# Reordered bias-add, expert-loop prologue and routing matmuls in the gated attention and mixture-of-experts block

A Trainium2 kernel in raw Bass, reviewed for correctness before it was run.

## The reference

~~~python
import numpy as np
import jax
import jax.numpy as jnp
def _softmax(x, axis=-1):
    return jax.nn.softmax(x, axis=axis)
def _gelu(x):
    return jax.nn.gelu(x, approximate=True)
def _silu(x):
    return jax.nn.silu(x)
def _sigmoid(x):
    return jax.nn.sigmoid(x)
def _layernorm(x, axis=-1, eps=1e-05):
    m = jnp.mean(x, axis=axis, keepdims=True)
    v = jnp.var(x, axis=axis, keepdims=True)
    return (x - m) / jnp.sqrt(v + eps)
def _scatter_add(tgt, idx, src, axis=0):
    return tgt.at[idx].add(src)
def _segment_sum(src, seg, n):
    return jax.ops.segment_sum(src, seg, n)
kernel_name = 'mk_flamingo_gated_d1_seqx_r8_bcef39'
def setup_inputs(seed: int=0):
    np.random.seed(seed)
    _w = jnp.asarray
    def _rec_inputs():
        import jax
        import jax.numpy as jnp
        _rk = jax.random.key(seed)
        x = 0.0001212 + 1 * jax.random.normal(jax.random.fold_in(_rk, 1), (8, 128, 128), jnp.float32)
        _lenS = 128 - jax.random.randint(jax.random.fold_in(_rk, 7), (8,), 0, max(1, 128 // 4) + 1, jnp.int32)
        _lenS2 = 128 - jax.random.randint(jax.random.fold_in(_rk, 8), (8,), 0, max(1, 128 // 4) + 1, jnp.int32)
        _ctx_1024P = jax.random.normal(jax.random.fold_in(_rk, 11), (8, 16, 128), jnp.float32)
        _ctx_1024c = jax.random.dirichlet(jax.random.fold_in(_rk, 511), 0.3 * jnp.ones((16,), jnp.float32), (8, 128))
        _ctx_1024t = jnp.einsum('bsk,bkd->bsd', _ctx_1024c, _ctx_1024P)
        _ctx_1024t = _ctx_1024t * jax.lax.rsqrt(jnp.mean(jnp.square(_ctx_1024t)) + 1e-12) * 0.953939
        ctx_1024 = -0.000125008 + 0.999885 * (_ctx_1024t + 0.3 * jax.random.normal(jax.random.fold_in(_rk, 611), (8, 128, 128), jnp.float32))
        _g = jax.random.normal(jax.random.fold_in(_rk, 9001), (2, 1), jnp.float32)
        _g = jnp.sign(_g) * jnp.maximum(jnp.abs(_g), 1.0) + (_g == 0) * 1.0
        g_xattn = _g[0]
        g_ffn = _g[1]
        return (x, ctx_1024, g_xattn, g_ffn)
    x, ctx_1024, g_xattn, g_ffn = _rec_inputs()
    def _L0_xattn_setup():
        import jax, jax.numpy as jnp
        import numpy as np
        B, L, D_MODEL, N_HEADS = (4, 1024, 128, 16)
        D_DEPTH = D_MODEL // N_HEADS
        def _split_heads(x):
            b, l, _ = x.shape
            return x.reshape(b, l, N_HEADS, D_DEPTH).transpose(0, 2, 1, 3)
        def _combine_heads(x):
            b, _, l, _ = x.shape
            return x.transpose(0, 2, 1, 3).reshape(b, l, D_MODEL)
        key = jax.random.key(seed)
        ks = jax.random.split(key, 8)
        s = 1.0 / np.sqrt(D_MODEL)
        return {'v': jax.random.normal(ks[0], (B, L, D_MODEL), dtype=jnp.float32), 'k': jax.random.normal(ks[1], (B, L, D_MODEL), dtype=jnp.float32), 'q': jax.random.normal(ks[2], (B, L, D_MODEL), dtype=jnp.float32), 'wq_w': jax.random.normal(ks[3], (D_MODEL, D_MODEL), dtype=jnp.float32) * s, 'wq_b': jnp.zeros((D_MODEL,), jnp.float32), 'wk_w': jax.random.normal(ks[4], (D_MODEL, D_MODEL), dtype=jnp.float32) * s, 'wk_b': jnp.zeros((D_MODEL,), jnp.float32), 'wv_w': jax.random.normal(ks[5], (D_MODEL, D_MODEL), dtype=jnp.float32) * s, 'wv_b': jnp.zeros((D_MODEL,), jnp.float32), 'wc_w': jax.random.normal(ks[6], (D_MODEL, D_MODEL), dtype=jnp.float32) * s, 'wc_b': jnp.zeros((D_MODEL,), jnp.float32)}
    _L0_xattn_all = _L0_xattn_setup()
    _L0_xattn_in = {k: v for k, v in _L0_xattn_all.items() if k in ('wq_w', 'wq_b', 'wk_w', 'wk_b', 'wv_w', 'wv_b', 'wc_w', 'wc_b')}
    del _L0_xattn_all
    def _L0_ffn_setup():
        import jax, jax.numpy as jnp
        import numpy as np
        B, S, D, E, F = (2, 256, 128, 8, 512)
        key = jax.random.key(seed)
        ks = jax.random.split(key, 4)
        return {'hidden_states': jax.random.normal(ks[0], (B, S, D), dtype=jnp.float32), 'Wr': jax.random.normal(ks[1], (D, E), dtype=jnp.float32) * (1.0 / np.sqrt(D)), 'W1': jax.random.normal(ks[2], (E, D, F), dtype=jnp.float32) * (1.0 / np.sqrt(D)), 'b1': jnp.zeros((E, F), dtype=jnp.float32), 'W2': jax.random.normal(ks[3], (E, F, D), dtype=jnp.float32) * (1.0 / np.sqrt(F)), 'b2': jnp.zeros((E, D), dtype=jnp.float32)}
    _L0_ffn_all = _L0_ffn_setup()
    _L0_ffn_in = {k: v for k, v in _L0_ffn_all.items() if k in ('Wr', 'W1', 'b1', 'W2', 'b2')}
    del _L0_ffn_all
    return {'x': x, 'ctx_1024': ctx_1024, 'g_xattn': g_xattn, 'g_ffn': g_ffn, 'L0_xattn_wq_w': _L0_xattn_in['wq_w'], 'L0_xattn_wq_b': _L0_xattn_in['wq_b'], 'L0_xattn_wk_w': _L0_xattn_in['wk_w'], 'L0_xattn_wk_b': _L0_xattn_in['wk_b'], 'L0_xattn_wv_w': _L0_xattn_in['wv_w'], 'L0_xattn_wv_b': _L0_xattn_in['wv_b'], 'L0_xattn_wc_w': _L0_xattn_in['wc_w'], 'L0_xattn_wc_b': _L0_xattn_in['wc_b'], 'L0_ffn_Wr': _L0_ffn_in['Wr'], 'L0_ffn_W1': _L0_ffn_in['W1'], 'L0_ffn_b1': _L0_ffn_in['b1'], 'L0_ffn_W2': _L0_ffn_in['W2'], 'L0_ffn_b2': _L0_ffn_in['b2']}
def reference(x, ctx_1024, g_xattn, g_ffn, L0_xattn_wq_w, L0_xattn_wq_b, L0_xattn_wk_w, L0_xattn_wk_b, L0_xattn_wv_w, L0_xattn_wv_b, L0_xattn_wc_w, L0_xattn_wc_b, L0_ffn_Wr, L0_ffn_W1, L0_ffn_b1, L0_ffn_W2, L0_ffn_b2):
    import jax
    import jax.numpy as jnp
    def _L0_xattn_ref(v, k, q, wq_w, wq_b, wk_w, wk_b, wv_w, wv_b, wc_w, wc_b):
        import jax, jax.numpy as jnp
        import numpy as np
        B, L, D_MODEL, N_HEADS = (4, 1024, 128, 16)
        D_DEPTH = D_MODEL // N_HEADS
        def _split_heads(x):
            b, l, _ = x.shape
            return x.reshape(b, l, N_HEADS, D_DEPTH).transpose(0, 2, 1, 3)
        def _combine_heads(x):
            b, _, l, _ = x.shape
            return x.transpose(0, 2, 1, 3).reshape(b, l, D_MODEL)
        q_heads = jax.nn.elu(_split_heads(q @ wq_w + wq_b)) + 1.0
        k_heads = jax.nn.elu(_split_heads(k @ wk_w + wk_b)) + 1.0
        v_heads = _split_heads(v @ wv_w + wv_b)
        k_cumsum = jnp.cumsum(k_heads, axis=1)
        attn_free = q_heads * (k_heads / k_cumsum) * v_heads
        return _combine_heads(attn_free) @ wc_w + wc_b
    def _L0_ffn_ref(hidden_states, Wr, W1, b1, W2, b2):
        import jax, jax.numpy as jnp
        import numpy as np
        B, S, D, E, F = (2, 256, 128, 8, 512)
        b, s, d = hidden_states.shape
        e = Wr.shape[1]
        x = hidden_states.reshape(b * s, d)
        router_logits = x @ Wr
        router_probs = jax.nn.softmax(router_logits, axis=-1)
        expert_idx = jnp.argmax(router_probs, axis=-1)
        p_max = jnp.max(router_probs, axis=-1, keepdims=True)
        def expert_mlp(w1, bb1, w2, bb2):
            h = jax.nn.gelu(x @ w1 + bb1, approximate=False)
            return h @ w2 + bb2
        outs = jax.vmap(expert_mlp)(W1, b1, W2, b2)
        onehot = jax.nn.one_hot(expert_idx, e, dtype=x.dtype)
        next_states = jnp.einsum('te,etd->td', onehot, outs)
        out = p_max * next_states
        return out.reshape(b, s, d)
    x = x + jnp.tanh(g_xattn[0]) * _L0_xattn_ref(ctx_1024, ctx_1024, _layernorm(x, axis=-1), L0_xattn_wq_w, L0_xattn_wq_b, L0_xattn_wk_w, L0_xattn_wk_b, L0_xattn_wv_w, L0_xattn_wv_b, L0_xattn_wc_w, L0_xattn_wc_b)
    x = x + jnp.tanh(g_ffn[0]) * _L0_ffn_ref(_layernorm(x, axis=-1), L0_ffn_Wr, L0_ffn_W1, L0_ffn_b1, L0_ffn_W2, L0_ffn_b2)
    return x
_drawn_inputs = setup_inputs
def setup_inputs(seed=0):
    import zlib
    import numpy as np
    out = dict(_drawn_inputs(seed))
    spreads = {'L0_xattn_wq_b': (0.0, 0.27),
     'L0_xattn_wk_b': (0.0, 0.34),
     'L0_xattn_wv_b': (0.0, 0.1),
     'L0_xattn_wc_b': (0.0, 0.1),
     'L0_ffn_b1': (0.0, 0.345),
     'L0_ffn_b2': (0.0, 0.1)}
    factors = {}
    for name, (base, spread) in spreads.items():
        noise = np.random.default_rng([zlib.crc32(name.encode()), seed]).standard_normal(out[name].shape)
        drawn = base * np.exp(spread * noise) if base else spread * noise
        out[name] = jnp.asarray(drawn.astype(out[name].dtype))
    for name, factor in factors.items():
        out[name] = (out[name] * factor).astype(out[name].dtype)
    return out
~~~

## The kernel before

This version passed the check below.

~~~python
from contextlib import ExitStack
import concourse.bass as bass
from concourse import mybir
ALU = mybir.AluOpType
ACT = mybir.ActivationFunctionType
F32 = mybir.dt.float32
BF16 = mybir.dt.bfloat16
I32 = mybir.dt.int32
U32 = mybir.dt.uint32
AX_X = mybir.AxisListType.X
P = 128
HEADS = 16
EPS = 1e-5
NO_TOKEN = 65535
def gated_block_kernel(nc, x, ctx, kq_params, vcr_params, w1, w2, b2, out):
    B, S, D = x.shape
    E, _, F = w1.shape
    T = B * S
    NT = T // P
    NH = 2
    TH = NT // NH
    W = TH * P
    FC = F // P
    BLOCKS = (T + E * (P - 1)) // P
    RING = 3
    G = BLOCKS // RING
    PACKS = [(0, 1), (1, RING)] + [(RING * g, RING * (g + 1)) for g in range(1, G)]
    WARM, WARM_START = 4, 7
    AHEAD = 2 * RING
    MU, RS, GATE, ID, ROW = D, D + 1, D + 2, D + 3, D + 4
    assert S == P and D == P and W == 512 and F == 512 and BLOCKS == G * RING and E == 8
    x_rows = x.rearrange("b p d -> p b d")
    ctx_rows = ctx.rearrange("b p d -> p b d")
    out_rows = out.rearrange("b p d -> (b p) d")
    NONE = E * T
    SLOTS = NONE + P
    COPIES = 5
    assert SLOTS % (P * COPIES) == 0
    slots = nc.dram_tensor("slots", (SLOTS, ROW), F32).ap()
    with ExitStack() as stack:
        def sb(name, shape, dt=F32):
            return stack.enter_context(nc.sbuf_tensor(name, shape, dt))
        def sem(name):
            return stack.enter_context(nc.semaphore(name))
        x_sb = sb("x_sb", [P, NT, D])
        c_sb = sb("c_sb", [P, NT, D])
        kq_sb = sb("kq_sb", [P, 2 * D + 4])
        wk_sb, wq_sb = kq_sb[:, 0:D], kq_sb[:, D:2 * D]
        bk_sb, bq_sb, g_sb = kq_sb[:, 2 * D:2 * D + 1], kq_sb[:, 2 * D + 1:2 * D + 2], kq_sb[:, 2 * D + 2:2 * D + 4]
        vcr_sb = sb("vcr_sb", [P, 3 * D + E + 1 + E * FC])
        wv_sb, wc_sb, wr_sb = vcr_sb[:, 0:D], vcr_sb[:, D:2 * D], vcr_sb[:, 2 * D:2 * D + E]
        bv_sb, bc_sb = vcr_sb[:, 2 * D + E:2 * D + E + 1], vcr_sb[:, 2 * D + E + 1:3 * D + E + 1]
        b1_sb = vcr_sb[:, 3 * D + E + 1:].rearrange("p (e c) -> p e c", c=FC)
        b2_sb = sb("b2_sb", [P, E, D])
        w2_sb = [sb(f"w2_sb{c}", [P, E, D]) for c in range(FC)]
        diff = sb("diff", [P, P])
        ident = sb("ident", [P, P])
        diff_i = sb("diff_i", [P, P], I32)
        centre = sb("centre", [P, P])
        depth_diff = sb("depth_diff", [P, P], I32)
        same_depth = sb("same_depth", [P, P])
        minus_half = sb("minus_half", [P, TH])
        head_sum = sb("head_sum", [P, P])
        before = sb("before", [P, P], BF16)
        ones = sb("ones", [P, P], BF16)
        rev = sb("rev", [P, E])
        ediff = sb("ediff", [P, E, E])
        not_later = sb("not_later", [P, E, E])
        first_slot = sb("first_slot", [P, BLOCKS])
        expert_slot = sb("expert_slot", [1, TH, E], BF16)
        no_rows = sb("no_rows", [P, SLOTS // P // COPIES * ROW], U32)
        stats = sb("stats", [P, NT, 6])
        mv = sb("mv", [P, NT, 2])
        xn = sb("xn", [P, NT, D])
        tg = sb("tg", [P, 2])
        xb = sb("xb", [P, NT, D])
        cT, xnT, kexp, krelu, qexp, qrelu, kf, qf, inv, v, vk, vqk, attn = (
            sb(n, [P, T]) for n in ("cT", "xnT", "kexp", "krelu", "qexp", "qrelu", "kf", "qf", "inv", "v", "vk", "vqk", "attn"))
        gated_bc = sb("gated_bc", [P, D])
        rows = sb("rows", [P, NT, ROW])
        stats2 = sb("stats2", [P, NT, 6])
        x1T = sb("x1T", [P, T])
        wr_centred = sb("wr_centred", [P, E])
        below_scaled = sb("below_scaled", [P, NT, E])
        top = sb("top", [P, NT])
        below = sb("below", [P, NT, E])
        expo = sb("expo", [P, NT, E])
        total = sb("total", [P, NT])
        pmax = sb("pmax", [P, NT])
        hit = sb("hit", [P, NT, E])
        score = sb("score", [P, NT, E])
        best = sb("best", [P, NT])
        onehot = sb("onehot", [P, NT, E], BF16)
        padded = sb("padded", [P, E], I32)
        room = sb("room", [P, E], I32)
        eprod = sb("eprod", [P, E, E])
        stop_of = sb("stop_of", [P, E])
        passed = sb("passed", [P, BLOCKS, E])
        eb_f = sb("eb_f", [P, BLOCKS])
        eb = sb("eb", [1, BLOCKS], I32)
        placed = sb("placed", [P, NT, E])
        pos_f = sb("pos_f", [P, NT])
        room_before = sb("room_before", [1, BLOCKS, E])
        used_before = sb("used_before", [1, BLOCKS])
        slot_sum = sb("slot_sum", [1, BLOCKS])
        start_f = sb("start_f", [1, BLOCKS])
        start = sb("start", [1, BLOCKS], I32)
        pos = sb("pos", [P, NT], I32)
        slot_rows = sb("slot_rows", [P, BLOCKS, ROW])
        sx = sb("sx", [P, BLOCKS, D])
        sxT = sb("sxT", [P, BLOCKS, P])
        w1_sb = sb("w1_sb", [P, RING, F])
        hid = sb("hid", [P, RING, FC, P])
        gelu_warm = sb("gelu_warm", [P, 1])
        xb2 = sb("xb2", [P, RING, D])
        res = sb("res", [P, BLOCKS, D])
        ps = [stack.enter_context(nc.psum_tensor(f"ps{i}", [P, 512], F32)) for i in range(8)]
        x_in = [sem(f"x_in{h}") for h in range(NH)]
        c_in = [sem(f"c_in{h}") for h in range(NH)]
        kq_in, vcr_in, b2_in, w2_in = sem("kq_in"), sem("vcr_in"), sem("b2_in"), sem("w2_in")
        slots_cleared, slots_written = sem("slots_cleared"), sem("slots_written")
        rows_in = [sem(f"rows_in{p}") for p in range(len(PACKS))]
        w1_in = [sem(f"w1_in{u}") for u in range(RING)]
        stored = sem("stored")
        diff_made, ident_made, masks_made, ones_made, norow_made, ids_made, iotas_made = (
            sem(n) for n in ("diff_made", "ident_made", "masks_made", "ones_made", "norow_made", "ids_made", "iotas_made"))
        half_made, eps_done, eps2_done = sem("half_made"), sem("eps_done"), sem("eps2_done")
        inv_done, gbc_done = sem("inv_done"), sem("gbc_done")
        centre_made, wrc_ps, wrc_done = sem("centre_made"), sem("wrc_ps"), sem("wrc_done")
        x1T_ps, x1T_done, scaled_done, v_done, vk_done, vqk_done = (
            sem(n) for n in ("x1T_ps", "x1T_done", "scaled_done", "v_done", "vk_done", "vqk_done"))
        xn_done = sem("xn_done")
        depth_made, earlier_made = sem("depth_made"), sem("earlier_made")
        (st_done, mv_done, rstd_done, cT_ps, cT_done, xnT_ps, xnT_done, k_ps, q_ps, v_ps, sum_ps,
         k_act, q_act, kf_done, qf_done, attn_done, tg_done, xb_done, y_ps, x1_done) = (
            sem(n) for n in ("st_done", "mv_done", "rstd_done", "cT_ps", "cT_done", "xnT_ps", "xnT_done",
                             "k_ps", "q_ps", "v_ps", "sum_ps", "k_act", "q_act", "kf_done", "qf_done",
                             "attn_done", "tg_done", "xb_done", "y_ps", "x1_done"))
        (st2_done, mv2_done, rstd2_done, logit_ps, top_done, below_done,
         expo_done, total_done, pmax_done, gate_done, hit_done, score_done, best_done, onehot_done, count_ps,
         route_step, eb_done, place_done, pos_done) = (
            sem(n) for n in ("st2_done", "mv2_done", "rstd2_done", "logit_ps",
                             "top_done", "below_done", "expo_done", "total_done", "pmax_done",
                             "gate_done", "hit_done", "score_done", "best_done", "onehot_done", "count_ps",
                             "route_step", "eb_done", "place_done", "pos_done"))
        rank_ps, start_done, eslot_made, sx_done, sxT_ps, sxT_done, h_ps, hid_done, e_ps, xb2_done, res_done = (
            sem(n) for n in ("rank_ps", "start_done", "eslot_made", "sx_done", "sxT_ps", "sxT_done", "h_ps", "hid_done", "e_ps", "xb2_done", "res_done"))
        def pack_of(b):
            return next(p for p, (a, z) in enumerate(PACKS) if a <= b < z)
        block = stack.enter_context(nc.Block())
        @block.sync
        def _(sp):
            for h in range(NH):
                t = slice(h * TH, (h + 1) * TH)
                sp.dma_start(c_sb[:, t, :], ctx_rows[:, t, :]).then_inc(c_in[h], 16)
                sp.dma_start(x_sb[:, t, :], x_rows[:, t, :]).then_inc(x_in[h], 16)
            sp.dma_start(vcr_sb[:], vcr_params).then_inc(vcr_in, 16)
            sp.wait_ge(norow_made, 1)
            sp.dma_start(slots.rearrange("(p c b) r -> p c (b r)", p=P, c=COPIES),
                         no_rows[:].bitcast(F32).unsqueeze(1).broadcast_to([P, COPIES, SLOTS // P // COPIES * ROW]))\
              .then_inc(slots_cleared, 16)
            for c in range(FC):
                sp.dma_start(w2_sb[c][:], w2[:, c * P:(c + 1) * P, :].rearrange("e p d -> p e d")).then_inc(w2_in, 16)
            sp.dma_start(b2_sb[:], b2.unsqueeze(0).broadcast_to([P, E, D])).then_inc(b2_in, 16)
            def load_w1(b, u, used):
                e = sp.value_load(eb[0:1, bass.ds(b, 1)], min_val=0, max_val=E - 1)
                if used is not None:
                    sp.wait_ge(h_ps, used)
                sp.dma_start(w1_sb[:, u, :], w1[bass.ds(e, 1), :, :].rearrange("o d f -> d (o f)")).then_inc(w1_in[u], 16)
            sp.wait_ge(eb_done, 1)
            for u in range(RING):
                load_w1(u, u, None)
            sp.wait_ge(start_done, 1)
            firsts = [sp.value_load(start[0:1, b:b + 1], min_val=0, max_val=NONE) for b in range(AHEAD)]
            sp.wait_ge(slots_written, 16 * NT)
            for b in range(AHEAD):
                sp.dma_start(slot_rows[:, b, :], slots[bass.ds(firsts[b], P), :]).then_inc(rows_in[pack_of(b)], 16)
            with sp.Fori(1, G) as i:
                for u in range(RING):
                    load_w1(RING * i + u, u, RING * i + u - (RING - 1))
        @block.gpsimd
        def _(pool):
            pool.iota(diff[:], [[1, P]], base=P, channel_multiplier=-1,
                      allow_small_or_imprecise_dtypes=True).then_inc(diff_made, 1)
            pool.memset(minus_half[:], -0.5).then_inc(half_made, 1)
            pool.memset(no_rows[:], NO_TOKEN).then_inc(norow_made, 1)
            pool.iota(rows[:, :, ID].bitcast(I32), [[P, NT]], base=0, channel_multiplier=1).then_inc(ids_made, 1)
            def rstd(h, var, var_done, eps_done, done):
                pool.wait_ge(var_done, (h + 1) * TH)
                pool.tensor_scalar(var, var, EPS, None, ALU.add).then_inc(eps_done, 1)
                pool.wait_ge(eps_done, h + 1)
                pool.tensor_tensor(var, var, minus_half[:], ALU.pow).then_inc(done, 1)
            pool.iota(rev[:], [[-1, E]], base=E, channel_multiplier=0,
                      allow_small_or_imprecise_dtypes=True).then_inc(iotas_made, 1)
            pool.iota(ediff[:], [[1, E], [-1, E]], base=0, channel_multiplier=0,
                      allow_small_or_imprecise_dtypes=True).then_inc(iotas_made, 1)
            pool.iota(first_slot[:], [[P, BLOCKS]], base=0, channel_multiplier=0,
                      allow_small_or_imprecise_dtypes=True).then_inc(iotas_made, 1)
            pool.iota(expert_slot[:], [[0, TH], [T, E]], base=0, channel_multiplier=0,
                      allow_small_or_imprecise_dtypes=True).then_inc(eslot_made, 1)
            pool.wait_ge(half_made, 1)
            for h in range(NH):
                rstd(h, mv[:, h * TH:(h + 1) * TH, 1], mv_done, eps_done, rstd_done)
            def v_times_k(h):
                s = slice(h * W, (h + 1) * W)
                pool.wait_ge(v_done, h + 1)
                pool.wait_ge(kf_done, h + 1)
                pool.tensor_tensor(vk[:, s], v[:, s], kf[:, s], ALU.mult).then_inc(vk_done, 1)
            def times_q(h):
                s = slice(h * W, (h + 1) * W)
                pool.wait_ge(vk_done, h + 1)
                pool.wait_ge(qf_done, h + 1)
                pool.tensor_tensor(vqk[:, s], vk[:, s], qf[:, s], ALU.mult).then_inc(vqk_done, 1)
            def residual_base(h):
                ts = slice(h * TH, (h + 1) * TH)
                pool.tensor_tensor(xb[:, ts, :], x_sb[:, ts, :], gated_bc[:].unsqueeze(1).broadcast_to([P, TH, D]),
                                   ALU.add).then_inc(xb_done, 1)
            v_times_k(0)
            v_times_k(1)
            pool.wait_ge(tg_done, 1)
            pool.tensor_scalar(gated_bc[:], bc_sb, tg[:, 0:1], None, ALU.mult).then_inc(gbc_done, 1)
            pool.wait_ge(gbc_done, 1)
            residual_base(0)
            times_q(0)
            times_q(1)
            residual_base(1)
            for h in range(NH):
                rstd(h, rows[:, h * TH:(h + 1) * TH, RS], mv2_done, eps2_done, rstd2_done)
            pool.wait_ge(slots_cleared, 16)
            pool.wait_ge(ids_made, 1)
            for t in range(NT):
                if t % TH == 0:
                    pool.wait_ge(gate_done, t // TH + 1)
                    pool.wait_ge(pos_done, t // TH + 1)
                pool.indirect_dma_start(
                    out=slots, out_offset=bass.IndirectOffsetOnAxis(ap=pos[:, t:t + 1].bitcast(U32), axis=0),
                    in_=rows[:, t, :], in_offset=None).then_inc(slots_written, 16)
            pool.wait_ge(start_done, 1)
            pool.wait_ge(slots_written, 16 * NT)
            for b in range(AHEAD, BLOCKS):
                first = pool.value_load(start[0:1, b:b + 1], min_val=0, max_val=NONE)
                pool.dma_start(slot_rows[:, b, :], slots[bass.ds(first, P), :]).then_inc(rows_in[pack_of(b)], 16)
            for b in range(BLOCKS):
                pool.wait_ge(res_done, b + 1)
                pool.indirect_dma_start(
                    out=out_rows,
                    out_offset=bass.IndirectOffsetOnAxis(ap=slot_rows[:, b, ID:ID + 1].bitcast(U32), axis=0),
                    in_=res[:, b, :], in_offset=None, bounds_check=T - 1, oob_is_err=False).then_inc(stored, 16)
            pool.wait_ge(stored, 16 * BLOCKS)
        @block.scalar
        def _(act):
            act.dma_start(kq_sb[:], kq_params).then_inc(kq_in, 16)
            def copy_ct(h):
                act.wait_ge(cT_ps, h + 1)
                act.activation(cT[:, h * W:(h + 1) * W], ps[4 * h][:], ACT.Copy).then_inc(cT_done, 1)
            def elu_parts(h, ready, bank, exp, relu, bias, done):
                s = slice(h * W, (h + 1) * W)
                act.wait_ge(ready, h + 1)
                act.activation(exp[:, s], bank[:], ACT.Exp, bias=bias).then_inc(done, 1)
                act.activation(relu[:, s], bank[:], ACT.Relu, bias=bias).then_inc(done, 1)
            def copy_xnt(h):
                act.wait_ge(xnT_ps, h + 1)
                act.activation(xnT[:, h * W:(h + 1) * W], ps[4 * h + 1][:], ACT.Copy).then_inc(xnT_done, 1)
            act.wait_ge(kq_in, 16)
            act.activation(tg[:], g_sb, ACT.Tanh).then_inc(tg_done, 1)
            def value(h):
                act.wait_ge(v_ps, h + 1)
                act.activation(v[:, h * W:(h + 1) * W], ps[4 * h + 1][:], ACT.Identity, bias=bv_sb).then_inc(v_done, 1)
            copy_ct(0)
            elu_parts(0, k_ps, ps[2], kexp, krelu, bk_sb, k_act)
            copy_ct(1)
            act.wait_ge(vcr_in, 16)
            value(0)
            elu_parts(1, k_ps, ps[6], kexp, krelu, bk_sb, k_act)
            act.wait_ge(wrc_ps, 1)
            act.activation(wr_centred[:], ps[7][:, 0:E], ACT.Copy).then_inc(wrc_done, 1)
            copy_xnt(0)
            value(1)
            copy_xnt(1)
            elu_parts(0, q_ps, ps[3], qexp, qrelu, bq_sb, q_act)
            elu_parts(1, q_ps, ps[7], qexp, qrelu, bq_sb, q_act)
            def copy_x1t(h):
                act.wait_ge(x1T_ps, h + 1)
                act.activation(x1T[:, h * W:(h + 1) * W], ps[4 * h + 3][:], ACT.Copy).then_inc(x1T_done, 1)
            def exp_below(h):
                ts = slice(h * TH, (h + 1) * TH)
                act.wait_ge(scaled_done, h + 1)
                act.activation(expo[:, ts, :], below_scaled[:, ts, :], ACT.Exp).then_inc(expo_done, 1)
            copy_x1t(0)
            copy_x1t(1)
            exp_below(0)
            exp_below(1)
            act.wait_ge(expo_done, NH)
            act.activation(gelu_warm[:], expo[:, 0, 0:1], ACT.Gelu)
            def copy_sxt(p):
                a, z = PACKS[p]
                act.wait_ge(sxT_ps, p + 1)
                act.activation(sxT[:, a:z, :],
                               ps[6 + p % 2][:, 0:(z - a) * P].rearrange("p (b s) -> p b s", s=P),
                               ACT.Copy).then_inc(sxT_done, 1)
            def gelu(b, u, read):
                e = act.value_load(eb[0:1, bass.ds(b, 1)], min_val=0, max_val=E - 1)
                if read is not None:
                    act.wait_ge(e_ps, read)
                act.wait_ge(h_ps, b + 1)
                for c in range(FC):
                    last = act.activation(hid[:, u, c, :], ps[u][:, c * P:(c + 1) * P], ACT.Gelu,
                                          bias=b1_sb[:, bass.ds(e, 1), c])
                last.then_inc(hid_done, 1)
            act.wait_ge(eb_done, 1)
            copy_sxt(0)
            copy_sxt(1)
            for b in range(2 * RING):
                gelu(b, b % RING, b - (RING - 1) if b >= RING else None)
                if b + 2 < len(PACKS):
                    copy_sxt(b + 2)
            with act.Fori(2, G) as i:
                for u in range(RING):
                    gelu(RING * i + u, u, RING * i + u - (RING - 1))
        @block.vector
        def _(dve):
            dve.memset(ones[:], 1.0).then_inc(ones_made, 1)
            dve.wait_ge(diff_made, 1)
            dve.tensor_scalar(ident[:], diff[:], float(P), None, ALU.is_equal).then_inc(ident_made, 1)
            dve.tensor_copy(diff_i[:], diff[:]).then_inc(depth_made, 1)
            dve.tensor_scalar(before[:], diff[:], float(P), None, ALU.is_gt).then_inc(masks_made, 1)
            dve.wait_ge(depth_made, 1)
            dve.tensor_scalar(depth_diff[:], diff_i[:], D // HEADS - 1, None, ALU.bitwise_and).then_inc(depth_made, 1)
            dve.wait_ge(depth_made, 2)
            dve.tensor_scalar(same_depth[:], depth_diff[:], 0.0, None, ALU.is_equal).then_inc(depth_made, 1)
            dve.wait_ge(depth_made, 3)
            dve.scalar_tensor_tensor(head_sum[:], diff[:], float(P), same_depth[:], ALU.is_ge, ALU.mult).then_inc(masks_made, 1)
            dve.wait_ge(ident_made, 1)
            dve.tensor_scalar(centre[:], ident[:], 1.0 / D, None, ALU.subtract).then_inc(centre_made, 1)
            def mean_var(h, src, stats, pair, st_done, mv_done):
                for t in range(h * TH, (h + 1) * TH):
                    dve.bn_stats(stats[:, t, :], src[:, t, 0:D]).then_inc(st_done, 1)
                for t in range(h * TH, (h + 1) * TH):
                    dve.wait_ge(st_done, t + 1)
                    dve.bn_aggr(pair[:, t, :], stats[:, t, :]).then_inc(mv_done, 1)
            for h in range(NH):
                dve.wait_ge(x_in[h], 16)
                mean_var(h, x_sb, stats, mv, st_done, mv_done)
            def normalise(h):
                dve.wait_ge(rstd_done, h + 1)
                for t in range(h * TH, (h + 1) * TH):
                    last = dve.tensor_scalar(xn[:, t, :], x_sb[:, t, :], mv[:, t, 0:1], mv[:, t, 1:2],
                                             ALU.subtract, ALU.mult)
                last.then_inc(xn_done, 1)
            def elu_sum(dst, exp, relu, h, arrived, done):
                s = slice(h * W, (h + 1) * W)
                dve.wait_ge(arrived, 2 * h + 2)
                dve.scalar_tensor_tensor(dst[:, s], exp[:, s], 1.0, relu[:, s], ALU.min, ALU.add).then_inc(done, 1)
            def inverse(h):
                dve.wait_ge(sum_ps, h + 1)
                dve.reciprocal(inv[:, h * W:(h + 1) * W], ps[4 * h][:]).then_inc(inv_done, 1)
            elu_sum(kf, kexp, krelu, 0, k_act, kf_done)
            normalise(0)
            normalise(1)
            elu_sum(kf, kexp, krelu, 1, k_act, kf_done)
            inverse(0)
            elu_sum(qf, qexp, qrelu, 0, q_act, qf_done)
            elu_sum(qf, qexp, qrelu, 1, q_act, qf_done)
            inverse(1)
            for h in range(NH):
                s = slice(h * W, (h + 1) * W)
                dve.wait_ge(inv_done, h + 1)
                dve.wait_ge(vqk_done, h + 1)
                dve.tensor_tensor(attn[:, s], vqk[:, s], inv[:, s], ALU.mult).then_inc(attn_done, 1)
            dve.wait_ge(iotas_made, 3)
            dve.tensor_scalar(not_later[:], ediff[:], 0.0, None, ALU.is_ge).then_inc(earlier_made, 1)
            def add_attention(h):
                ts = slice(h * TH, (h + 1) * TH)
                dve.wait_ge(y_ps, h + 1)
                dve.wait_ge(xb_done, h + 1)
                dve.scalar_tensor_tensor(rows[:, ts, 0:D], ps[4 * h + 2][:].rearrange("p (t d) -> p t d", d=D), tg[:, 0:1],
                                         xb[:, ts, :], ALU.mult, ALU.add).then_inc(x1_done, 1)
            def mean_var2(h):
                dve.wait_ge(x1_done, h + 1)
                mean_var(h, rows, stats2, rows[:, :, MU:MU + 2], st2_done, mv2_done)
            te = [P, TH, E]
            def choose(h):
                ts = slice(h * TH, (h + 1) * TH)
                logit = ps[4 * h][:, 0:TH * E].rearrange("p (t e) -> p t e", e=E)
                dve.wait_ge(logit_ps, h + 1)
                dve.reduce_max(top[:, ts], logit, AX_X).then_inc(top_done, 1)
                dve.wait_ge(top_done, h + 1)
                dve.tensor_tensor(hit[:, ts, :], logit, top[:, ts].unsqueeze(2).broadcast_to(te),
                                  ALU.is_equal).then_inc(hit_done, 1)
                dve.tensor_tensor(below[:, ts, :], logit, top[:, ts].unsqueeze(2).broadcast_to(te),
                                  ALU.subtract).then_inc(below_done, 1)
                dve.wait_ge(rstd2_done, h + 1)
                dve.wait_ge(below_done, h + 1)
                dve.tensor_tensor(below_scaled[:, ts, :], below[:, ts, :],
                                  rows[:, ts, RS:RS + 1].broadcast_to(te), ALU.mult).then_inc(scaled_done, 1)
                dve.wait_ge(hit_done, h + 1)
                dve.tensor_tensor(score[:, ts, :], hit[:, ts, :], rev[:].unsqueeze(1).broadcast_to(te),
                                  ALU.mult).then_inc(score_done, 1)
                dve.wait_ge(score_done, h + 1)
                dve.reduce_max(best[:, ts], score[:, ts, :], AX_X).then_inc(best_done, 1)
                dve.wait_ge(best_done, h + 1)
                dve.tensor_tensor(onehot[:, ts, :], score[:, ts, :], best[:, ts].unsqueeze(2).broadcast_to(te),
                                  ALU.is_equal).then_inc(onehot_done, 1)
            def gates(h):
                ts = slice(h * TH, (h + 1) * TH)
                dve.wait_ge(expo_done, h + 1)
                dve.reduce_sum(total[:, ts], expo[:, ts, :], AX_X).then_inc(total_done, 1)
                dve.wait_ge(total_done, h + 1)
                dve.reciprocal(pmax[:, ts], total[:, ts]).then_inc(pmax_done, 1)
                dve.wait_ge(pmax_done, h + 1)
                dve.tensor_scalar(rows[:, ts, GATE], pmax[:, ts], tg[:, 1:2], None, ALU.mult).then_inc(gate_done, 1)
            def positions(h):
                ts = slice(h * TH, (h + 1) * TH)
                rank = ps[4 * h + 1][:, 0:TH * E].rearrange("p (t e) -> p t e", e=E)
                dve.wait_ge(rank_ps, h + 1)
                dve.tensor_tensor(placed[:, ts, :], rank, onehot[:, ts, :], ALU.mult).then_inc(place_done, 1)
                dve.wait_ge(place_done, 2 * h + 1)
                dve.reduce_sum(pos_f[:, ts], placed[:, ts, :], AX_X).then_inc(place_done, 1)
                dve.wait_ge(place_done, 2 * h + 2)
                dve.tensor_copy(pos[:, ts], pos_f[:, ts]).then_inc(pos_done, 1)
            add_attention(0)
            mean_var2(0)
            add_attention(1)
            mean_var2(1)
            choose(0)
            gates(0)
            positions(0)
            choose(1)
            gates(1)
            positions(1)
            dve.wait_ge(count_ps, 1)
            dve.tensor_scalar(padded[:], ps[0][:, 0:E], float(P - 1), None, ALU.add).then_inc(route_step, 1)
            dve.wait_ge(route_step, 1)
            dve.tensor_scalar(room[:], padded[:], 7, 7, ALU.logical_shift_right, ALU.logical_shift_left).then_inc(route_step, 1)
            dve.wait_ge(route_step, 2)
            dve.wait_ge(earlier_made, 1)
            dve.tensor_tensor(eprod[:], not_later[:], room[:].unsqueeze(1).broadcast_to([P, E, E]), ALU.mult).then_inc(route_step, 1)
            dve.wait_ge(route_step, 3)
            dve.reduce_sum(stop_of[:], eprod[:], AX_X).then_inc(route_step, 1)
            be = [P, BLOCKS, E]
            dve.wait_ge(route_step, 4)
            dve.tensor_tensor(passed[:], stop_of[:].unsqueeze(1).broadcast_to(be),
                              first_slot[:].unsqueeze(2).broadcast_to(be), ALU.is_le).then_inc(route_step, 1)
            dve.wait_ge(route_step, 5)
            dve.reduce_sum(eb_f[:], passed[:], AX_X).then_inc(route_step, 1)
            dve.tensor_tensor(room_before[:], passed[0:1, :, :], room[0:1, :].unsqueeze(1).broadcast_to([1, BLOCKS, E]),
                              ALU.mult).then_inc(route_step, 1)
            dve.wait_ge(route_step, 6)
            dve.tensor_scalar(eb[:], eb_f[0:1, :], float(E - 1), None, ALU.min).then_inc(eb_done, 1)
            dve.wait_ge(route_step, 7)
            dve.reduce_sum(used_before[:], room_before[:], AX_X).then_inc(route_step, 1)
            dve.scalar_tensor_tensor(slot_sum[:], eb_f[0:1, :], float(T), first_slot[0:1, :], ALU.mult, ALU.add).then_inc(route_step, 1)
            dve.wait_ge(route_step, 9)
            dve.tensor_tensor(start_f[:], slot_sum[:], used_before[:], ALU.subtract).then_inc(route_step, 1)
            dve.wait_ge(route_step, 10)
            dve.tensor_scalar(start[:], start_f[:], float(NONE), None, ALU.min).then_inc(start_done, 1)
            def normalise_slots(p):
                a, z = PACKS[p]
                dve.wait_ge(rows_in[p], 16 * (z - a))
                for b in range(a, z):
                    last = dve.tensor_scalar(sx[:, b, :], slot_rows[:, b, 0:D], slot_rows[:, b, MU:MU + 1],
                                             slot_rows[:, b, RS:RS + 1], ALU.subtract, ALU.mult)
                last.then_inc(sx_done, 1)
            def residual(b, u):
                e = dve.value_load(eb[0:1, bass.ds(b, 1)], min_val=0, max_val=E - 1)
                gate = slot_rows[:, bass.ds(b, 1), GATE]
                dve.scalar_tensor_tensor(xb2[:, u, :], b2_sb[:, bass.ds(e, 1), :].rearrange("p o d -> p (o d)"), gate,
                                         slot_rows[:, bass.ds(b, 1), 0:D].rearrange("p o d -> p (o d)"),
                                         ALU.mult, ALU.add).then_inc(xb2_done, 1)
                dve.wait_ge(xb2_done, b + 1)
                dve.wait_ge(e_ps, b + 1)
                dve.scalar_tensor_tensor(res[:, bass.ds(b, 1), :].rearrange("p o d -> p (o d)"), ps[3 + u][:, 0:D],
                                         gate, xb2[:, u, :], ALU.mult, ALU.add).then_inc(res_done, 1)
            dve.wait_ge(b2_in, 16)
            dve.wait_ge(eb_done, 1)
            for p in range(len(PACKS) - 2):
                normalise_slots(p)
            for u in range(RING):
                residual(u, u)
                if u < 2:
                    normalise_slots(len(PACKS) - 2 + u)
            with dve.Fori(1, G) as i:
                for u in range(RING):
                    residual(RING * i + u, u)
        @block.tensor
        def _(pe):
            def turn(dst, src):
                return pe.transpose(dst, src, ident[:])
            def keep_warm(products, bank):
                for _ in range(products):
                    pe.matmul(ps[bank][:].rearrange("p (t s) -> p t s", s=P), ones[:],
                              ones[:].unsqueeze(1).broadcast_to([P, TH, P]), start=True, stop=True)
            pe.wait_ge(ones_made, 1)
            keep_warm(WARM_START, 7)
            pe.wait_ge(ident_made, 1)
            def turn_c(h):
                pe.wait_ge(c_in[h], 16)
                for t in range(TH):
                    mm = turn(ps[4 * h][:, t * P:(t + 1) * P], c_sb[:, h * TH + t, :])
                mm.then_inc(cT_ps, 1)
            def turn_xn(h):
                pe.wait_ge(v_done, h + 1)
                pe.wait_ge(xn_done, h + 1)
                for t in range(TH):
                    mm = turn(ps[4 * h + 1][:, t * P:(t + 1) * P], xn[:, h * TH + t, :])
                mm.then_inc(xnT_ps, 1)
            def keys(h):
                pe.wait_ge(cT_done, h + 1)
                pe.matmul(ps[4 * h + 2][:], wk_sb, cT[:, h * W:(h + 1) * W], start=True, stop=True).then_inc(k_ps, 1)
            def queries(h):
                pe.wait_ge(xnT_done, h + 1)
                pe.matmul(ps[4 * h + 3][:], wq_sb, xnT[:, h * W:(h + 1) * W], start=True, stop=True).then_inc(q_ps, 1)
            def sums(h):
                pe.wait_ge(kf_done, h + 1)
                pe.matmul(ps[4 * h][:], head_sum[:], kf[:, h * W:(h + 1) * W], start=True, stop=True).then_inc(sum_ps, 1)
            def values(h):
                pe.matmul(ps[4 * h + 1][:], wv_sb, cT[:, h * W:(h + 1) * W], start=True, stop=True).then_inc(v_ps, 1)
            turn_c(0)
            keep_warm(2, 7)
            pe.wait_ge(kq_in, 16)
            keys(0)
            turn_c(1)
            keep_warm(1, 7)
            pe.wait_ge(vcr_in, 16)
            values(0)
            pe.wait_ge(centre_made, 1)
            pe.matmul(ps[7][:, 0:E], centre[:], wr_sb, start=True, stop=True).then_inc(wrc_ps, 1)
            keys(1)
            pe.wait_ge(masks_made, 2)
            sums(0)
            turn_xn(0)
            values(1)
            queries(0)
            turn_xn(1)
            sums(1)
            pe.wait_ge(wrc_done, 1)
            queries(1)
            pe.wait_ge(q_act, 2 * NH)
            keep_warm(2 * WARM, 7)
            pe.wait_ge(inv_done, NH)
            keep_warm(2, 7)
            for h in range(NH):
                pe.wait_ge(attn_done, h + 1)
                for t in range(TH):
                    mm = pe.matmul(ps[4 * h + 2][:, t * P:(t + 1) * P], attn[:, (h * TH + t) * P:(h * TH + t + 1) * P],
                                   wc_sb, start=True, stop=True)
                mm.then_inc(y_ps, 1)
            def turn_x1(h):
                pe.wait_ge(x1_done, h + 1)
                for t in range(TH):
                    mm = turn(ps[4 * h + 3][:, t * P:(t + 1) * P], rows[:, h * TH + t, 0:D])
                mm.then_inc(x1T_ps, 1)
            def logits(h):
                pe.wait_ge(x1T_done, h + 1)
                for t in range(TH):
                    mm = pe.matmul(ps[4 * h][:, t * E:(t + 1) * E], x1T[:, (h * TH + t) * P:(h * TH + t + 1) * P],
                                   wr_centred[:], start=True, stop=True)
                mm.then_inc(logit_ps, 1)
            def ranks(h):
                R = ps[4 * h + 1]
                a, z = h * TH, (h + 1) * TH
                pe.wait_ge(onehot_done, h + 1)
                pe.matmul(R[:, 0:TH * E], ones[0:1, :], expert_slot[:].rearrange("o t e -> o (t e)"), start=True, stop=False)
                for t in range(z - 1):
                    to = max(t + 1 - a, 0)
                    pe.matmul(R[:, to * E:TH * E].rearrange("p (t e) -> p t e", e=E), ones[:],
                              onehot[:, t:t + 1, :].broadcast_to([P, TH - to, E]),
                              start=False, stop=False, skip_group_check=True)
                pe.matmul(R[:, 0:TH * E], before[:], onehot[:, a:z, :].rearrange("p t e -> p (t e)"),
                          start=False, stop=True).then_inc(rank_ps, 1)
            turn_x1(0)
            logits(0)
            turn_x1(1)
            pe.wait_ge(eslot_made, 1)
            ranks(0)
            logits(1)
            ranks(1)
            for t in range(NT):
                mm = pe.matmul(ps[0][:, 0:E], ones[:], onehot[:, t, :], start=(t == 0), stop=(t == NT - 1))
            mm.then_inc(count_ps, 1)
            def turn_sx(p):
                a, z = PACKS[p]
                pe.wait_ge(sx_done, p + 1)
                if p >= 2:
                    pe.wait_ge(sxT_done, p - 1)
                for b in range(a, z):
                    mm = turn(ps[6 + p % 2][:, (b - a) * P:(b - a + 1) * P], sx[:, b, :])
                mm.then_inc(sxT_ps, 1)
            def hidden(b, u, nth):
                pe.wait_ge(w1_in[u], 16 * nth)
                for c in range(FC):
                    mm = pe.matmul(ps[u][:, c * P:(c + 1) * P], w1_sb[:, u, c * P:(c + 1) * P],
                                   sxT[:, bass.ds(b, 1), :].rearrange("p o s -> p (o s)"),
                                   start=True, stop=True)
                mm.then_inc(h_ps, 1)
            def expert(b):
                return pe.value_load(eb[0:1, bass.ds(b, 1)], min_val=0, max_val=E - 1)
            def result(b, u, e, read):
                to = ps[3 + u][:, 0:D]
                if read is not None:
                    pe.wait_ge(res_done, read)
                pe.wait_ge(hid_done, b + 1)
                for c in range(FC):
                    mm = pe.matmul(to, hid[:, u, c, :], w2_sb[c][:, bass.ds(e, 1), :].rearrange("p o d -> p (o d)"),
                                   start=(c == 0), stop=(c == FC - 1))
                mm.then_inc(e_ps, 1)
            pe.wait_ge(eb_done, 1)
            pe.wait_ge(w2_in, 16 * FC)
            keep_warm(WARM, 3)
            pe.wait_ge(w1_in[0], 16)
            keep_warm(WARM, 3)
            pe.wait_ge(w1_in[1], 16)
            keep_warm(WARM, 3)
            pe.wait_ge(slots_written, 16 * NT)
            keep_warm(WARM, 3)
            turn_sx(0)
            pe.wait_ge(sxT_done, 1)
            hidden(0, 0, 1)
            turn_sx(1)
            pe.wait_ge(sxT_done, 2)
            hidden(1, 1, 1)
            turn_sx(2)
            for b in range(2 * RING):
                e = expert(b)
                pe.wait_ge(sxT_done, pack_of(b + 2) + 1)
                hidden(b + 2, (b + 2) % RING, (b + 2) // RING + 1)
                result(b, b % RING, e, b - (RING - 1) if b >= RING else None)
                if b + 3 < len(PACKS):
                    turn_sx(b + 3)
            pe.wait_ge(sxT_done, len(PACKS))
            with pe.Fori(2, G - 1) as i:
                for u in range(RING):
                    b = RING * i + u
                    e = expert(b)
                    hidden(b + 2, (u + 2) % RING, i + 1 + (u + 2) // RING)
                    result(b, u, e, b - (RING - 1))
            for b in range(BLOCKS - RING, BLOCKS):
                e = expert(b)
                if b + 2 < BLOCKS:
                    hidden(b + 2, (b + 2) % RING, G)
                result(b, b % RING, e, b - (RING - 1))
_OUTS = [((8, 128, 128), 'float32')]
def kernel(**inputs):
    import numpy as _np
    import concourse.bacc as _bacc
    from concourse import mybir as _mybir
    from concourse.bass_utils import run_bass_kernel_spmd as _run
    a = {name: _np.asarray(value) for name, value in inputs.items()}
    P = 128
    def rows(v):
        return _np.broadcast_to(v, (P, v.shape[-1]))
    def column(v):
        return v.reshape(P, 1)
    laid = {
        'x': a['x'],
        'ctx': a['ctx_1024'],
        'kq_params': _np.concatenate([a['L0_xattn_wk_w'], a['L0_xattn_wq_w'], column(a['L0_xattn_wk_b']),
                                      column(a['L0_xattn_wq_b']), rows(a['g_xattn']), rows(a['g_ffn'])], axis=1),
        'vcr_params': _np.concatenate([a['L0_xattn_wv_w'], a['L0_xattn_wc_w'], a['L0_ffn_Wr'],
                                       column(a['L0_xattn_wv_b']), rows(a['L0_xattn_wc_b']),
                                       a['L0_ffn_b1'].reshape(-1, P).T], axis=1),
        'w1': a['L0_ffn_W1'],
        'w2': a['L0_ffn_W2'],
        'b2': a['L0_ffn_b2'],
    }
    nc = _bacc.Bacc("TRN2", target_bir_lowering=False, num_devices=1)
    arrays, args = {}, []
    for name, value in laid.items():
        value = _np.ascontiguousarray(value)
        arrays[f"in_{name}_dram"] = value
        args.append(nc.dram_tensor(f"in_{name}_dram", value.shape, _mybir.dt.from_np(value.dtype),
                                   kind="ExternalInput").ap())
    for i, (shape, dtype) in enumerate(_OUTS):
        dt = _mybir.dt.from_np(_np.dtype(dtype))
        args.append(nc.dram_tensor(f"out_{i}_dram", shape, dt, kind="ExternalOutput").ap())
    gated_block_kernel(nc, *args)
    r = _run(nc, [arrays], core_ids=[0])
    return r.results[0]["out_0_dram"]
~~~

## The change

The change shortens waits in the routing and expert phases. The vector engine computes each block's `b2 * gate + x1` term two blocks ahead of the step that needs the expert product, so `xb2` gets one slot per block. The tensor engine issues the second half's logits before the first half's ranks, and transposes the second pack of slot rows before the first hidden product. Bias and residual become separate helpers, as do the moment and aggregate steps, with a peeled head and tail around the vector loop.

~~~diff
--- before.py
+++ after.py
@@ -111,9 +111,9 @@
         sxT = sb("sxT", [P, BLOCKS, P])
         w1_sb = sb("w1_sb", [P, RING, F])
         hid = sb("hid", [P, RING, FC, P])
         gelu_warm = sb("gelu_warm", [P, 1])
-        xb2 = sb("xb2", [P, RING, D])
+        xb2 = sb("xb2", [P, BLOCKS, D])
         res = sb("res", [P, BLOCKS, D])
         ps = [stack.enter_context(nc.psum_tensor(f"ps{i}", [P, 512], F32)) for i in range(8)]
         x_in = [sem(f"x_in{h}") for h in range(NH)]
         c_in = [sem(f"c_in{h}") for h in range(NH)]
@@ -331,17 +331,19 @@
             dve.wait_ge(depth_made, 3)
             dve.scalar_tensor_tensor(head_sum[:], diff[:], float(P), same_depth[:], ALU.is_ge, ALU.mult).then_inc(masks_made, 1)
             dve.wait_ge(ident_made, 1)
             dve.tensor_scalar(centre[:], ident[:], 1.0 / D, None, ALU.subtract).then_inc(centre_made, 1)
-            def mean_var(h, src, stats, pair, st_done, mv_done):
+            def moments(h, src, stats, st_done):
                 for t in range(h * TH, (h + 1) * TH):
                     dve.bn_stats(stats[:, t, :], src[:, t, 0:D]).then_inc(st_done, 1)
+            def mean_var(h, stats, pair, st_done, mv_done):
                 for t in range(h * TH, (h + 1) * TH):
                     dve.wait_ge(st_done, t + 1)
                     dve.bn_aggr(pair[:, t, :], stats[:, t, :]).then_inc(mv_done, 1)
             for h in range(NH):
                 dve.wait_ge(x_in[h], 16)
-                mean_var(h, x_sb, stats, mv, st_done, mv_done)
+                moments(h, x_sb, stats, st_done)
+                mean_var(h, stats, mv, st_done, mv_done)
             def normalise(h):
                 dve.wait_ge(rstd_done, h + 1)
                 for t in range(h * TH, (h + 1) * TH):
                     last = dve.tensor_scalar(xn[:, t, :], x_sb[:, t, :], mv[:, t, 0:1], mv[:, t, 1:2],
@@ -374,11 +376,13 @@
                 dve.wait_ge(y_ps, h + 1)
                 dve.wait_ge(xb_done, h + 1)
                 dve.scalar_tensor_tensor(rows[:, ts, 0:D], ps[4 * h + 2][:].rearrange("p (t d) -> p t d", d=D), tg[:, 0:1],
                                          xb[:, ts, :], ALU.mult, ALU.add).then_inc(x1_done, 1)
+            def moments2(h):
+                dve.wait_ge(x1_done, h + 1)
+                moments(h, rows, stats2, st2_done)
             def mean_var2(h):
-                dve.wait_ge(x1_done, h + 1)
-                mean_var(h, rows, stats2, rows[:, :, MU:MU + 2], st2_done, mv2_done)
+                mean_var(h, stats2, rows[:, :, MU:MU + 2], st2_done, mv2_done)
             te = [P, TH, E]
             def choose(h):
                 ts = slice(h * TH, (h + 1) * TH)
                 logit = ps[4 * h][:, 0:TH * E].rearrange("p (t e) -> p t e", e=E)
@@ -418,10 +422,12 @@
                 dve.reduce_sum(pos_f[:, ts], placed[:, ts, :], AX_X).then_inc(place_done, 1)
                 dve.wait_ge(place_done, 2 * h + 2)
                 dve.tensor_copy(pos[:, ts], pos_f[:, ts]).then_inc(pos_done, 1)
             add_attention(0)
+            moments2(0)
             mean_var2(0)
             add_attention(1)
+            moments2(1)
             mean_var2(1)
             choose(0)
             gates(0)
             positions(0)
@@ -460,29 +466,42 @@
                 for b in range(a, z):
                     last = dve.tensor_scalar(sx[:, b, :], slot_rows[:, b, 0:D], slot_rows[:, b, MU:MU + 1],
                                              slot_rows[:, b, RS:RS + 1], ALU.subtract, ALU.mult)
                 last.then_inc(sx_done, 1)
-            def residual(b, u):
+            def add_bias(b):
                 e = dve.value_load(eb[0:1, bass.ds(b, 1)], min_val=0, max_val=E - 1)
-                gate = slot_rows[:, bass.ds(b, 1), GATE]
-                dve.scalar_tensor_tensor(xb2[:, u, :], b2_sb[:, bass.ds(e, 1), :].rearrange("p o d -> p (o d)"), gate,
+                dve.scalar_tensor_tensor(xb2[:, bass.ds(b, 1), :].rearrange("p o d -> p (o d)"),
+                                         b2_sb[:, bass.ds(e, 1), :].rearrange("p o d -> p (o d)"),
+                                         slot_rows[:, bass.ds(b, 1), GATE],
                                          slot_rows[:, bass.ds(b, 1), 0:D].rearrange("p o d -> p (o d)"),
                                          ALU.mult, ALU.add).then_inc(xb2_done, 1)
+            def residual(b, u):
                 dve.wait_ge(xb2_done, b + 1)
                 dve.wait_ge(e_ps, b + 1)
                 dve.scalar_tensor_tensor(res[:, bass.ds(b, 1), :].rearrange("p o d -> p (o d)"), ps[3 + u][:, 0:D],
-                                         gate, xb2[:, u, :], ALU.mult, ALU.add).then_inc(res_done, 1)
+                                         slot_rows[:, bass.ds(b, 1), GATE],
+                                         xb2[:, bass.ds(b, 1), :].rearrange("p o d -> p (o d)"),
+                                         ALU.mult, ALU.add).then_inc(res_done, 1)
             dve.wait_ge(b2_in, 16)
             dve.wait_ge(eb_done, 1)
             for p in range(len(PACKS) - 2):
                 normalise_slots(p)
-            for u in range(RING):
-                residual(u, u)
-                if u < 2:
-                    normalise_slots(len(PACKS) - 2 + u)
-            with dve.Fori(1, G) as i:
+            add_bias(0)
+            add_bias(1)
+            for b in range(RING):
+                add_bias(b + 2)
+                residual(b, b)
+                if b < 2:
+                    normalise_slots(len(PACKS) - 2 + b)
+            with dve.Fori(1, G - 1) as i:
                 for u in range(RING):
-                    residual(RING * i + u, u)
+                    b = RING * i + u
+                    add_bias(b + 2)
+                    residual(b, u)
+            for b in range(BLOCKS - RING, BLOCKS):
+                if b + 2 < BLOCKS:
+                    add_bias(b + 2)
+                residual(b, b % RING)
         @block.tensor
         def _(pe):
             def turn(dst, src):
                 return pe.transpose(dst, src, ident[:])
@@ -570,11 +589,11 @@
                           start=False, stop=True).then_inc(rank_ps, 1)
             turn_x1(0)
             logits(0)
             turn_x1(1)
+            logits(1)
             pe.wait_ge(eslot_made, 1)
             ranks(0)
-            logits(1)
             ranks(1)
             for t in range(NT):
                 mm = pe.matmul(ps[0][:, 0:E], ones[:], onehot[:, t, :], start=(t == 0), stop=(t == NT - 1))
             mm.then_inc(count_ps, 1)
@@ -614,10 +633,10 @@
             pe.wait_ge(slots_written, 16 * NT)
             keep_warm(WARM, 3)
             turn_sx(0)
             pe.wait_ge(sxT_done, 1)
+            turn_sx(1)
             hidden(0, 0, 1)
-            turn_sx(1)
             pe.wait_ge(sxT_done, 2)
             hidden(1, 1, 1)
             turn_sx(2)
             for b in range(2 * RING):
~~~

## The check

The check is the build for the chip, then a run in the instruction-level simulator with its race detector on. The run must end, and the outputs must be finite and agree with the reference within bounds. The ways it can end:

A. it passes
B. a data race: two accesses to the same memory (SBUF, PSUM or DRAM) that nothing orders, a PSUM bank conflict among them
C. a semaphore race: a wait that different increments can meet, or an increment or clear that is not ordered with a wait and can change what the wait sees
D. deadlock or hang: instructions wait on each other for ever, whether the build finds the cycle, the simulator stops, or the run times out
E. NaN or inf turns up in an output or on the way
F. wrong values: finite, but they differ from the reference by more than the check allows
G. a read of memory that was never written or still holds another tile's data, or an access out of bounds
H. the build refuses the kernel: no space, an operand or instruction that the hardware rules do not allow, or a check of the builder such as low-precision accumulation
I. the chip stops the program with an error

## The review, before the run

Constants: BLOCKS = 2040 // 128 = 15, RING = 3, G = 5, and PACKS = (0,1), (1,3), (3,6), (6,9), (9,12), (12,15).

**Bias pipeline, the riskiest part.**
- `add_bias` runs for 0 and 1, then 2, 3, 4 in the head. `Fori(1, G - 1)` gives i = 1..3, so b = 3..11 and bias blocks 5..13. The tail adds 14 under `if b + 2 < BLOCKS`. That is 15 calls in block order, none repeated.
- `residual` covers 0..2, 3..11 and 12..14, also 15 calls in order. `res_done` therefore still reaches 15 for the gpsimd stores.
- The largest dynamic index is 3·3 + 2 + 2 = 13, inside `eb`, `slot_rows` and `xb2`.
- `dve.wait_ge(xb2_done, b + 1)` now runs with up to b+3 increments issued. All come from the vector engine in order, so the (b+1)th belongs to block b. `st_done` already uses this form: four `bn_stats` are issued, then waited for one by one.
- `xb2` has one slot per block, so nothing is reused in flight. With three slots the lookahead of two would also have relied on in-order reuse; here that question does not arise.

**Slot rows.** `add_bias` contains no `rows_in` wait, so the earlier waits must cover it. `normalise_slots(0..3)` covers blocks 0..8 before any bias. Packs 4 and 5 (blocks 9..14) are waited for after `residual(0)` and `residual(1)`. Block 9 is first used by `add_bias` at b = 7. `b2_in` and `eb_done` are waited for above the first call.

**Vector/tensor cycle.** `add_bias` waits on no tensor work. `residual(0)` needs `e_ps` 1, which `result(0)` gives before `turn_sx(3)`. `turn_sx(4)` needs `sx_done` 5, which follows `residual(0)`; `turn_sx(5)` needs 6, which follows `residual(1)`. `result(b)` still waits for `res_done` b-2 before reusing `ps[3 + u]`. No cycle.

**`logits(1)` before `ranks(0)`.**
- It writes `ps[4]`, last read by `inverse(1)`; `pe.wait_ge(inv_done, NH)` covers that.
- Its input waits for `x1T_done` 2. ACT runs `copy_x1t(1)` before `exp_below(0)`, and `add_attention(1)` depends on neither logits nor ranks.
- `ranks(0)` accumulates in `ps[1]`, another bank, so the groups do not clear each other's bits.
- `choose(1)` writes only tiles 4..7 of `onehot` and follows `positions(0)`, which waits for `rank_ps` 1.
- The count matmul into `ps[0]` still follows `onehot_done`, after `choose(0)` has read its logits.

**`turn_sx(1)` before `hidden(0)`.** It writes `ps[7]`, whose last reader, `copy_x1t(1)`, was ordered by `x1T_done` 2. It needs `sx_done` 2, which waits for row loads, `b2_in` and `eb_done`, none of which needs `hidden(0)`. ACT reaches `copy_sxt(1)` before `gelu(0)`, so it cannot block. `hidden(0)` reads `sxT` block 0 after `sxT_done` 1 while ACT fills blocks 1..2. `turn_sx(2)` reuses `ps[6]` after `sxT_done` ≥ 1.

**Moments split.** Arguments match the new signatures. Both call sites keep the old instruction order and the `x1_done` wait.

**Space.** `xb2` grows from 1536 to 7680 bytes per partition. All SBUF tensors sum to about 168 KB per partition, against the roughly 208 KiB that the Trainium skill's SBUF page gives as usable.

**Shapes, numerics.** `xb2[:, bass.ds(b, 1), :].rearrange(...)` has the same form as the existing `res` operand. Every `xb2` block is written before it is read. The arithmetic per element is unchanged.

**Least trust.** The bias instruction now has four register-held addresses (output, two inputs, scalar) where it had three. A builder limit there would refuse the kernel, but nothing shown suggests one. Second is dynamic slicing of `xb2` under the race detector. `res` is already accessed at dynamic blocks while neighbouring blocks are in flight, and that version passed.

A 94%, B 1.5%, C 1%, D 1%, E 0.2%, F 0.8%, G 0.5%, H 0.8%, I 0.2%.

Forecast: A.

## The result

The version passed the check.

## An earlier try

An earlier version of this change failed with a data race:

~~~text
RaceCondition: Single-core race (core 0)
WRITE(xb2) without proper synchronization with prior op READ(xb2) which is DVE instruction #110, but this WRITE is only synchronized with DVE instructions through #107.
Prior Instruction I-1225 : DVE TensorScalarPtr wait:S[e_ps]>=1 out=[dt.float32@res_set:[[1920, 128], [1, 128]]] in=[dt.float32@ps3_set:[[512, 128], [1, 128]], dt.float32@slot_rows_set+130:[[1980, 128], [132, 1]], dt.float32@xb2_set:[[384, 128], [1, 128]]] op0=AluOpType.mult reverse0=False op1=AluOpType.add reverse1=False apply_transpose=False is_tensor_scalar_addr=False is_scalar_tensor_tensor=True is_tensor_tensor_scan=False negate_second_output=False  update:S[res_done]++1
Current Instruction I-1239 : DVE TensorScalarPtr out=[dt.float32@xb2_set:[[384, 128], [1, 128]]] in=[dt.float32@b2_sb_set:R[DVE_tmp_1244][[1024, 128], [1, 128]], dt.float32@slot_rows_set+526:[[1980, 128], [132, 1]], dt.float32@slot_rows_set+396:[[1980, 128], [1, 128]]] op0=AluOpType.mult reverse0=False op1=AluOpType.add reverse1=False apply_transpose=False is_tensor_scalar_addr=False is_scalar_tensor_tensor=True is_tensor_tensor_scan=False negate_second_output=False  update:S[xb2_done]++1
~~~

From that version to this one:

~~~diff
--- before.py
+++ after.py
@@ -112,7 +112,7 @@
         w1_sb = sb("w1_sb", [P, RING, F])
         hid = sb("hid", [P, RING, FC, P])
         gelu_warm = sb("gelu_warm", [P, 1])
-        xb2 = sb("xb2", [P, RING, D])
+        xb2 = sb("xb2", [P, BLOCKS, D])
         res = sb("res", [P, BLOCKS, D])
         ps = [stack.enter_context(nc.psum_tensor(f"ps{i}", [P, 512], F32)) for i in range(8)]
         x_in = [sem(f"x_in{h}") for h in range(NH)]
@@ -467,9 +467,10 @@
                     last = dve.tensor_scalar(sx[:, b, :], slot_rows[:, b, 0:D], slot_rows[:, b, MU:MU + 1],
                                              slot_rows[:, b, RS:RS + 1], ALU.subtract, ALU.mult)
                 last.then_inc(sx_done, 1)
-            def add_bias(b, u):
+            def add_bias(b):
                 e = dve.value_load(eb[0:1, bass.ds(b, 1)], min_val=0, max_val=E - 1)
-                dve.scalar_tensor_tensor(xb2[:, u, :], b2_sb[:, bass.ds(e, 1), :].rearrange("p o d -> p (o d)"),
+                dve.scalar_tensor_tensor(xb2[:, bass.ds(b, 1), :].rearrange("p o d -> p (o d)"),
+                                         b2_sb[:, bass.ds(e, 1), :].rearrange("p o d -> p (o d)"),
                                          slot_rows[:, bass.ds(b, 1), GATE],
                                          slot_rows[:, bass.ds(b, 1), 0:D].rearrange("p o d -> p (o d)"),
                                          ALU.mult, ALU.add).then_inc(xb2_done, 1)
@@ -477,27 +478,28 @@
                 dve.wait_ge(xb2_done, b + 1)
                 dve.wait_ge(e_ps, b + 1)
                 dve.scalar_tensor_tensor(res[:, bass.ds(b, 1), :].rearrange("p o d -> p (o d)"), ps[3 + u][:, 0:D],
-                                         slot_rows[:, bass.ds(b, 1), GATE], xb2[:, u, :],
+                                         slot_rows[:, bass.ds(b, 1), GATE],
+                                         xb2[:, bass.ds(b, 1), :].rearrange("p o d -> p (o d)"),
                                          ALU.mult, ALU.add).then_inc(res_done, 1)
             dve.wait_ge(b2_in, 16)
             dve.wait_ge(eb_done, 1)
             for p in range(len(PACKS) - 2):
                 normalise_slots(p)
-            add_bias(0, 0)
-            add_bias(1, 1)
+            add_bias(0)
+            add_bias(1)
             for b in range(RING):
-                add_bias(b + 2, (b + 2) % RING)
+                add_bias(b + 2)
                 residual(b, b)
                 if b < 2:
                     normalise_slots(len(PACKS) - 2 + b)
             with dve.Fori(1, G - 1) as i:
                 for u in range(RING):
                     b = RING * i + u
-                    add_bias(b + 2, (u + 2) % RING)
+                    add_bias(b + 2)
                     residual(b, u)
             for b in range(BLOCKS - RING, BLOCKS):
                 if b + 2 < BLOCKS:
-                    add_bias(b + 2, (b + 2) % RING)
+                    add_bias(b + 2)
                 residual(b, b % RING)
         @block.tensor
         def _(pe):
~~~

## Which parts matter

Each of these was run through the same check:

- the change without its part at lines 115 to 115 (from `xb2 = sb("xb2", [P, RING, D])`) of the kernel before: was refused by the build ("IndexError: For AP AP { tensor: Py(0x7f49ce348680), offset: Int(0), ap: BoxedI64Pairs([[384, 128], [128, 3], [1, 128]]), const_val: None, runtime_checks: RuntimeChecks(None), dep_tracking_offset: None }, index DynSlice(start=3, size=1, step=1), with start_max=3, for dimension 1 is out of range [0, 3). This range may be overly conservative - you can refine it with nc.s_assert_within/ge/le() /   line 695, in kernel: gated_block_kernel(nc, *args) /   line 320, in gated_block_kernel: @block.vector")

## Why

**`xb2`.** This is the place the evidence decides. The earlier try had the same lookahead of two, but kept `xb2 = sb("xb2", [P, RING, D])` and wrote slot `(b + 2) % RING`.

- That slot equals `(b - 1) % 3`, which `residual(b - 1)` has just read.
- The operands in the tool message name the pair. The read takes `slot_rows_set+130`, the gate of block 0. The write takes `slot_rows_set+396`, and 396 = 3 · 132, so it is block 3.
- Code order was `residual(0)`, `normalise_slots(4)`, `add_bias(3, 0)`. The detector refused this: the write was "only synchronized with DVE instructions through #107", while the read is #110. Program order on one engine did not count.

The version before had three slots and passed. There the write for block b sat directly before its own `dve.wait_ge(xb2_done, b + 1)`. When block b was written, the wait in `residual(b - 1)` had covered block b-1's bias, which was issued after `residual(b - 3)`, the last reader of the slot.

With the lookahead, the bias of block b-1 is issued at trip b-3, before `residual(b - 3)`. Before `add_bias(b + 2)`, the same wait therefore covers readers only up to `residual(b - 4)`. The tensor engine's route through `res_done` covers no more: `result(b - 1)` waits for `res_done` ≥ b-3, which is also `residual(b - 4)`. At trips 3 and 4, the `sx_done` waits of `turn_sx(4)` and `turn_sx(5)` carry it one reader further, to `residual(b - 3)`. Three slots need `residual(b - 1)`, and nothing covers it.

The final version gives each block its own slot, `xb2 = sb("xb2", [P, BLOCKS, D])`. No slot is written twice, so no reader has to finish first.

By the same count, four or five slots would still race and six would be the fewest. A three-slot ring with an added `dve.wait_ge(res_done, b)` before `add_bias(b + 2)` should also be ordered. None of these was run.

**The size and the index go together.** Restoring only the old size was refused by the build: `DynSlice(start=3, size=1, step=1)` is out of range `[0, 3)`. That is `add_bias(3)`, made in the head at b = 1. This run shows the two must match; the earlier try shows the race.

**Write before read.** `residual(b)` still waits on `xb2_done` ≥ b+1. Up to b+3 increments may have been issued, but all come from the vector engine in order, so the count b+1 means block b. The Trainium skill's page "VectorE: DVE Perf Modes" says a same-engine read-after-write is not made safe by the pipeline flush. Dropping this wait would leave that read with no semaphore order for most blocks (not run).

**Trip counts.** The head biases 0..4, `Fori(1, G - 1)` biases 5..13, and the tail biases 14. Leaving the loop at `Fori(1, G)` with the tail kept would issue three residuals too many and index blocks 15 and 16, past the end of `xb2` (not run).

**Tensor reorders.**
- `logits(1)` writes `ps[4]`, whose last reader `inverse(1)` is covered by `pe.wait_ge(inv_done, NH)`.
- Its input needs `add_attention(1)` and `copy_x1t(1)`, which precede `choose(0)` and `exp_below(0)` in code order. Holding `ranks(0)` behind it closes no cycle.
- `turn_sx(1)` writes `ps[7]`, last read by `copy_x1t(1)`, and `logits(1)` waited for `x1T_done` 2.
- ACT runs `copy_sxt(1)` before `gelu(0)`, so it does not need `hidden(0)` first.

**Not settled.** The reorders and the moments split stand in both tries. Neither was run alone; their safety rests on the final pass and the code. No timing is shown, so whether the change is faster is open.

## On a chip

The pass says nothing of speed, and no chip run is shown. The Trainium skill's page "ScalarE: Activation LUTs" describes table-based results (`exp` measured up to 165 ULP off), so the margin of `Exp`, `Tanh` and `Gelu` against the reference on silicon stays open. The ordering itself rests on explicit semaphore waits and separate slots in the code, not on simulator timing.

## The review in hindsight

The forecast was right, and the deciding step was "`xb2` has one slot per block, so nothing is reused in flight." The next sentence, "With three slots the lookahead of two would also have relied on in-order reuse", points at exactly the weakness of the earlier try. The race report confirms that in-order reuse on the vector engine is not accepted as ordering.

One step was left short. The review did not work out why three slots had been sound before the change: the `xb2_done` wait of the preceding block covered the old reader, and the lookahead takes that cover away. Writing this down would have turned "relied on in-order reuse" into a definite race for the smaller buffer.

The least trust went to a possible builder limit on four register-held addresses. The build accepted the instruction, and the review itself said that nothing shown suggested such a limit. The index check that it made (13 is inside `xb2`) is the one that the run without the larger buffer fails, first at index 3.

## What to carry to other kernels

When a producer is moved ahead of its consumer on the same engine, recount which earlier reads the existing waits still cover before each slot is written again. A wait that covered the old reader may cover too little once the awaited write is issued earlier, and the race detector does not accept program order on the vector engine in its place. Either give each trip its own slot or find a wait that covers the reader, keep the wait between each write and its own read, and change the buffer's size and its index together.
